# A change to a kernel

A Trainium2 kernel in Tile for eight cores. Each change is traced through the code before it is run; then its result is given, and at the end why.

## The inputs

From the reference program:

~~~python
kernel_name = 'mk_seq_postln_d1_jaxref_r8_e239b9'
~~~

The reference program's inputs, by name, type and shape, before any split over the cores:

~~~text
L0_attn_x: bfloat16 [4, 1024, 128]
L0_attn_W_attn: bfloat16 [384, 128]
L0_attn_b_attn: bfloat16 [384]
L0_attn_W_proj: bfloat16 [128, 128]
L0_attn_b_proj: bfloat16 [128]
L0_ffn_Wr: bfloat16 [128, 8]
L0_ffn_br: bfloat16 [8]
L0_ffn_W1: bfloat16 [8, 128, 512]
L0_ffn_b1: bfloat16 [8, 512]
L0_ffn_W2: bfloat16 [8, 512, 128]
L0_ffn_b2: bfloat16 [8, 128]
~~~

## The kernel

This version passes the check below. Lines that stand in the diff are not repeated here, as marked.

~~~python
import math
from contextlib import ExitStack
import ml_dtypes
import numpy as np
import concourse.bass as bass
import concourse.tile as tile
from concourse import mybir
from concourse.kernels.custom_comms.operand import get_peer_info
from concourse.libnrt import ArmIdentity
F32 = mybir.dt.float32
BF16 = mybir.dt.bfloat16
ALU = mybir.AluOpType
ACTF = mybir.ActivationFunctionType
ENG = mybir.EngineType
PSUM = bass.MemoryType.PSUM
T, C, NH, HD, E, H = 1024, 128, 16, 8, 8, 512
NM = 4
NKB = 8
def input_shard_spec():
    return {"L0_attn_x": (("core_a", "core_b"), None, None)}
def _tables():
    theta = 1.0 / 10000.0 ** (2.0 * np.arange(HD // 2, dtype=np.float32) / HD)
    seq = np.arange(1, T + 1, dtype=np.float32)
    ang = np.einsum("n,d->nd", seq, theta).astype(np.float32)
    ang = np.concatenate([ang, ang], axis=-1)
    f = (np.cos(ang) + np.sin(ang)).astype(np.float32)
    fk = np.tile(f.T, (NH, 1))
    fq = np.stack([fk[:, j::2] for j in range(2)])
    k = np.arange(128)[:, None]
    i = np.arange(64)[None, :]
    tri = np.stack([(2 * i + j >= k) for j in range(2)]).astype(np.float32)
    rmask = np.zeros((128, 4), np.float32)
    for p in range(128):
        rmask[p, (p // HD) % 4] = 1.0
    return (np.ascontiguousarray(fk), np.ascontiguousarray(fq), tri, rmask,
            np.eye(128, dtype=np.float32))
def phys_of_rank(arm, r):
    base = arm.logical - arm.logical % 8
    for k in range(128):
        a = ArmIdentity(k, n=128)
        if a.logical == base + r:
            return a.pa
# ... lines 43 to 48 stand in the diff
    out = outs[0]
    fk_np, fq_np, tri_np, rmask_np, id_np = _tables()
    fk_d = nc.inline_tensor(fk_np, name="fk_tab")
    tri_d = nc.inline_tensor(tri_np.astype(ml_dtypes.bfloat16), name="tri_tab")
    rmask_d = nc.inline_tensor(rmask_np, name="rmask_tab")
    id_d = nc.inline_tensor(id_np, name="id_tab")
    jv = nc.sync.snap(nc.sync.partition_id() & 1)
    with ExitStack() as ctx:
# ... lines 57 to 67 stand in the diff
        wa = C1([128, 3, C], BF16, "wa")
        xq = C1([128, NM, C], BF16, "xq")
        idf = C1([128, 128], F32, "idf")
        fk = C1([128, T], F32, "fk")
        tri = C1([128, 64], BF16, "tri")
        ba = C1([128, 3], BF16, "ba")
        rmask = C1([128, 4], F32, "rmask")
        bv = C1([128, C], BF16, "bv")
        bp = C1([128, C], BF16, "bp")
        wp = C1([128, C], BF16, "wp")
        wr = C1([128, E], BF16, "wr")
        wr0 = C1([128, E], BF16, "wr0")
        w1 = C1([128, E, H], BF16, "w1")
        w1r = C1([128, E, H], BF16, "w1r")
        w2 = C1([128, E, 4, C], BF16, "w2")
        b2p = C1([128, C], BF16, "b2p")
        xv = x_in.rearrange("(m p two) c -> two p m c", two=2, p=128)
        nc.sync.dma_start(out=xk[:, 0:2, :], in_=x_in[0:256, :].rearrange("(k p) c -> p k c", p=128))
        nc.scalar.dma_start(out=wa[:], in_=ins["L0_attn_W_attn"].rearrange("(s o) c -> o s c", s=3))
        nc.sync.dma_start(out=fk[:, 0:256], in_=fk_d[:, 0:256])
        nc.sync.dma_start(out=tri[:], in_=tri_d[bass.ds(jv, 1)].squeeze(0))
        nc.sync.dma_start(out=xk[:, 2:8, :], in_=x_in[256:1024, :].rearrange("(k p) c -> p k c", p=128))
# ... lines 90 to 99 stand in the diff
        kTg = C1([128, 4, T], BF16, "kTg")
        vx = C1([128, NKB, NH, HD + 1], BF16, "vx")
        pd = [C1([128, NH, 128], BF16, f"pd{i}") for i in range(2)]
        x1b = [C1([128, C], BF16, f"x1b{m}") for m in range(NM)]
        x1T = [C1([128, C], F32, f"x1T{m}") for m in range(NM)]
        gT = [C1([128, 128], BF16, f"gT{m}") for m in range(NM)]
        mhalf = C1([128, 1], F32, "mhalf")
        eps = C1([128, 1], F32, "eps")
        land = C1([128, NM, 8, C], BF16, "land")
        nc.vector.memset(zz[:], 0.0)
        for g in range(4):
            nc.vector.memset(kTg[:, g, 0:256], 0.0)
        nc.vector.memset(pd[0][:], 0.0)
        nc.vector.memset(vx[:, 0:2], 1.0)
        nc.gpsimd.memset(idb[:], 1.0)
        nc.gpsimd.affine_select(idb[:], idb[:], [[-1, 128]], ALU.is_equal, 0.0, base=0, channel_multiplier=1)
        with nc.allow_non_contiguous_dma("small bias columns"):
            nc.gpsimd.dma_start(out=ba[:], in_=ins["L0_attn_b_attn"].rearrange("(s o) -> o s", s=3))
        nc.gpsimd.dma_start(out=rmask[:], in_=rmask_d[:, :])
        nc.gpsimd.dma_start(out=bv[:], in_=ins["L0_attn_b_attn"][256:384].partition_broadcast(128))
        for g in range(4):
            nc.gpsimd.memset(kTg[:, g, 256:512], 0.0)
        nc.gpsimd.memset(vx[:, 2:4], 1.0)
        nc.gpsimd.dma_start(out=bp[:], in_=ins["L0_attn_b_proj"][:].partition_broadcast(128))
        nc.gpsimd.dma_start(out=wr[0:127], in_=ins["L0_ffn_Wr"][0:127, :])
        nc.gpsimd.dma_start(out=wr0[:], in_=ins["L0_ffn_Wr"][127, :].partition_broadcast(128))
        nc.gpsimd.dma_start(out=wr[127:128], in_=ins["L0_ffn_br"][:].rearrange("(o e) -> o e", o=1))
        for g in range(4):
            nc.gpsimd.memset(kTg[:, g, 512:1024], 0.0)
        nc.gpsimd.memset(vx[:, 4:8], 1.0)
        nc.gpsimd.memset(b2p[:], 0.0)
        nc.gpsimd.dma_start(out=b2p[0:8, :], in_=ins["L0_ffn_b2"][:, :])
        for t in x1b + x1T:
            nc.gpsimd.memset(t[:], 1.0)
        for t in gT:
            nc.gpsimd.memset(t[:], 0.0)
        nc.gpsimd.memset(mhalf[:], -0.5)
        nc.gpsimd.memset(eps[:], 1e-5)
        nc.gpsimd.memset(pd[1][:], 0.0)
        nc.gpsimd.memset(land[:], 0.0)
        baf = C1([128, 3], F32, "baf")
        wrf = C1([128, E], F32, "wrf")
        wT = C1([128, 3, C], BF16, "wT")
        wpT = C1([128, C], BF16, "wpT")
        xkT = C1([128, T], BF16, "xkT")
        kT = C1([128, T], BF16, "kT")
        qT = C1([128, 512], BF16, "qT")
# ... lines 147 to 432 stand in the diff
                if not r:
                    cc.wait_entry_barrier(synchronizes=[land[:]])
                    tot = sum(bin(get_peer_info(phys_of_rank(arm, s), arm.pa).peer_dma_mask).count("1") for s in range(1, 8))
                for recv, ms in zip(cc.sems, SENDS):
                    if r:
                        info = get_peer_info(arm.pa, tgt)
                        for m in ms:
                            cc.remote_dma(land[:, m, r, :], land[:, m, 0, :], remote_sem=recv,
                                          pid=info.peer_pid, routing_id=info.peer_routing_id,
                                          dma_engine_mask=info.peer_dma_mask)
                    else:
                        cc.wait_inc(recv, tot * len(ms), acquire=[land[:, m, 1:8, :] for m in ms])
        ov = out.rearrange("b (m p j) c -> m p b (j c)", m=NM, j=2)
        for ms in SENDS:
            for k, m in enumerate(ms):
                [nc.sync, nc.scalar][k % 2].dma_start(
                    out=ov[m], in_=land[:, m, :, :].rearrange("p (b j) c -> p b (j c)", j=2))
~~~

## The check

Each version is built for the chip and then run in the instruction-level simulator with its race detector on. The run must end, and the outputs must be finite and agree with the reference within bounds. A version can fail by a data race, a semaphore race, a deadlock, NaN or inf, wrong values, a read of memory that it has not written, or a refusal by the build. The simulator fills memory that was never written with NaN and refuses most reads of bytes that still belong to an earlier tile. Tile gives a tile its slot at its first write; tiles of one tag take their slots in the order in which the code first writes them, while other ready work may be reordered; a deadlock over slots is found when the kernel is built.

## Change 1, to the kernel above

~~~diff
--- before.py
+++ after.py
@@ -43,6 +43,72 @@
     raise AssertionError
 ORDER = (0, 3, 2, 1)
 SENDS = ((0, 3), (2,), (1,))
+class Task:
+    def __init__(self, eng, dur, fn, deps, prio, acq, rel, ready):
+        self.eng, self.dur, self.fn, self.prio, self.acq, self.rel, self.ready = eng, dur, fn, prio, acq, rel, ready
+        self.deps = [d for d in deps if d is not None]
+        self.start = self.end = self.tok = None
+class Sched:
+    WIN = 0.12
+    def __init__(self, tokens, free):
+        self.tokens = {k: [0.0] * n for k, n in tokens.items()}
+        self.free = dict(free)
+        self.tasks = []
+        self.last = None
+    def add(self, eng, dur, fn, deps=(), prio=50.0, acq=(), rel=None, ready=0.0):
+        t = Task(eng, dur, fn, deps, prio, acq, rel, ready)
+        self.tasks.append(t)
+        return t
+    def slot(self, t, at=0.0):
+        c = []
+        for i, k in enumerate(t.acq):
+            if k[0] == "x":
+                if self.last.start is None:
+                    continue
+                k = "s" + k[1:]
+            if self.tokens[k]:
+                c.append((max(min(self.tokens[k]), at), i, k))
+        return min(c) if c else None
+    def est(self, t):
+        e = max(self.free[t.eng], t.ready)
+        for d in t.deps:
+            if d.start is None:
+                return None
+            e = max(e, d.end + (0.13 if d.eng == t.eng == "DVE" else 0.0 if d.eng == t.eng else 0.3 if d.eng == "Pool" else 0.22))
+        if t.acq:
+            best = self.slot(t)
+            if best is None:
+                return None
+            e = max(e, best[0])
+        return e
+    def run(self):
+        left = list(self.tasks)
+        self.tasks = []
+        while left:
+            by = {}
+            for t in left:
+                e = self.est(t)
+                if e is not None:
+                    by.setdefault(t.eng, []).append((e, t))
+            assert by, "no task can run"
+            pick = None
+            for c in by.values():
+                lo = min(e for e, _ in c)
+                e, t = min(((e, t) for e, t in c if e <= lo + self.WIN), key=lambda x: (x[1].prio, x[0]))
+                if pick is None or e < pick[0]:
+                    pick = (e, t)
+            e, t = pick
+            left.remove(t)
+            t.start = e
+            if t.acq:
+                k = self.slot(t, e)[2]
+                self.tokens[k].remove(min(self.tokens[k]))
+                t.tok = k
+            r = t.fn(t)
+            t.end = e + (r if isinstance(r, float) else t.dur)
+            self.free[t.eng] = t.end
+            if t.rel is not None:
+                self.tokens[t.rel.tok].append(t.end + 0.22)
 def kernel(tc, ins, outs):
     nc = tc.nc
     x_in = ins["L0_attn_x"][0]
@@ -57,11 +123,11 @@
         P = lambda name, bufs=1, **kw: ctx.enter_context(tc.tile_pool(name=name, bufs=bufs, **kw))
         cst = P("cst")
         wk = P("wk", 4)
-        pp = P("pp", 8)
-        hbp = P("hbp", 2)
-        ps_s = P("ps_s", 2, space=PSUM)
+        pp = P("pp", 12)
+        hbp = P("hbp", 4)
+        ps_3 = P("ps_3", 1, space=PSUM)
+        ps_2 = P("ps_2", 1, space=PSUM)
         ps_a = P("ps_a", 1, space=PSUM)
-        ps_m = P("ps_m", 1, space=PSUM)
         ps_h = P("ps_h", 2, space=PSUM)
         C1 = lambda shape, dt, name: cst.tile(shape, dt, name=name)
         xk = C1([128, NKB, C], BF16, "xk")
@@ -90,10 +156,10 @@
         nc.sync.dma_start(out=fk[:, 256:1024], in_=fk_d[:, 256:1024])
         nc.sync.dma_start(out=xq[:], in_=xv[bass.ds(jv, 1)].squeeze(0))
         nc.sync.dma_start(out=wp[:], in_=ins["L0_attn_W_proj"][:, :])
+        nc.sync.dma_start(out=idf[:], in_=id_d[:, :])
         nc.sync.dma_start(out=w1[0:127], in_=ins["L0_ffn_W1"][:, 0:127, :].rearrange("e d h -> d e h"))
         nc.sync.dma_start(out=w1r[:], in_=ins["L0_ffn_W1"][:, 127, :].partition_broadcast(128))
         nc.sync.dma_start(out=w1[127:128, :, :], in_=ins["L0_ffn_b1"].rearrange("e (o h) -> o e h", o=1))
-        nc.sync.dma_start(out=idf[:], in_=id_d[:, :])
         nc.sync.dma_start(out=w2[:], in_=ins["L0_ffn_W2"].rearrange("e (p c) d -> p e c d", c=4))
         idb = C1([128, 128], BF16, "idb")
         zz = C1([128, 512], BF16, "zz")
@@ -147,286 +213,362 @@
         qm = C1([128, NM, 4, 128], BF16, "qm")
         xr = C1([128, NM, C], F32, "xr")
         scale = 1.0 / math.sqrt(HD)
-        def fill(warm, n):
+        def warm_up(n):
+            warm = ps_3.tile([128, 512], F32, name="warm", tag="s")
             for _ in range(n):
                 nc.tensor.matmul(warm[:], zz[:, 0:128], zz[:], start=True, stop=True)
-        def keys_T(k0, n, eng):
-            px = ps_h.tile([128, 512], BF16, name="px", tag="h")
+        sc = Sched({"h": 2, "s3": 1, "s2": 1, "acc": 1, "p": 8, "hb": 2},
+                   {"PE": 3.3, "ACT": 2.5, "DVE": 3.0, "Pool": 16.5, "none": 0.0})
+        psum = {"h": ps_h, "s3": ps_3, "s2": ps_2, "acc": ps_a}
+        add = sc.add
+        XA, XB = 3.3, 6.0
+        def ptile(t, shape, dt, name):
+            tag = {"h": "h", "acc": "acc"}.get(t.tok, "s")
+            t.tile = psum[t.tok].tile(shape, dt, name=name, tag=tag)
+            return t.tile
+        def wt_fn(t):
+            pt = ptile(t, [128, 3, C], BF16, "pt")
+            for k in range(3):
+                nc.tensor.transpose(pt[:, k, :], wa[:, k, :], idb[:])
+        t_baf = add("DVE", 0.1, lambda t: nc.vector.tensor_copy(baf[:], ba[:]) and None, prio=0, ready=4.0)
+        t_wt = add("PE", 0.3, wt_fn, prio=0, acq=("h",), ready=3.4)
+        t_w = add("ACT", 0.37, lambda t: nc.scalar.copy(wT[:], t_wt.tile[:]) and None, [t_wt], 0, rel=t_wt)
+        t_x, t_k, t_g, t_v, t_q = {}, {}, {}, {}, {}
+        def keys_T(k0, n, ready, prio):
+            def fn(t):
+                px = ptile(t, [128, 512], BF16, "px")
+                for q in range(n):
+                    nc.tensor.transpose(px[:, q * 128:(q + 1) * 128], xk[:, k0 + q, :], idb[:])
+            a = add("PE", 0.07 * n, fn, prio=prio, acq=("h",), ready=ready)
+            b = add("DVE", 0.07 * n + 0.07, lambda t: nc.vector.tensor_copy(
+                xkT[:, k0 * 128:(k0 + n) * 128], a.tile[:, 0:n * 128]) and None, [a], prio, rel=a)
             for q in range(n):
-                nc.tensor.transpose(px[:, q * 128:(q + 1) * 128], xk[:, k0 + q, :], idb[:])
-            eng(xkT[:, k0 * 128:(k0 + n) * 128], px[:, 0:n * 128])
-        def keys_K(lo, n):
-            pk = ps_h.tile([128, 512], F32, name="pk", tag="h")
-            sl = slice(lo, lo + n)
-            nc.tensor.matmul(pk[:, 0:n], wT[:, 1, :], xkT[:, sl], start=True, stop=True)
-            nc.vector.scalar_tensor_tensor(kT[:, sl], pk[:, 0:n], baf[:, 1:2], fk[:, sl], op0=ALU.add, op1=ALU.mult)
-        def keys_G(lo, n, engs):
-            for g in range(4):
-                r, sl = slice(32 * g, 32 * g + 32), slice(lo, lo + n)
-                engs[g % len(engs)](kTg[r, g, sl], kT[r, sl])
-        def queries(m):
-            pq = ps_h.tile([128, 128], F32, name="pq", tag="h")
-            nc.tensor.matmul(pq[:], wT[:, 0, :], xkT[:, bass.ds(jpe + 256 * m, 128, 2)], start=True, stop=True)
-            nc.vector.scalar_tensor_tensor(qT[:, 128 * m:128 * m + 128], pq[:], baf[:, 0:1],
-                                           fk[:, bass.ds(jdv + 256 * m, 128, 2)], op0=ALU.add, op1=ALU.mult)
-        def q_mask(m, r, eng):
-            o, i = qm[:, m, r, :], qT[:, 128 * m:128 * m + 128]
-            if eng is nc.scalar:
-                nc.scalar.activation(o, i, ACTF.Copy, scale=rmask[:, r:r + 1])
-            else:
-                eng.tensor_scalar(o, i, rmask[:, r:r + 1], None, op0=ALU.mult)
-        def keys_V(k0, n):
-            pv = ps_h.tile([128, 4, C], F32, name="pv", tag="h")
+                t_x[k0 + q] = b
+        def keys_K(k0, n, prio, ready=0.0):
+            w, sl = n * 128, slice(k0 * 128, (k0 + n) * 128)
+            def fn(t):
+                pk = ptile(t, [128, 512], F32, "pk")
+                nc.tensor.matmul(pk[:, 0:w], wT[:, 1, :], xkT[:, sl], start=True, stop=True)
+            a = add("PE", 0.066 * n, fn, [t_w] + [t_x[k0 + q] for q in range(n)], prio, acq=("h",))
+            b = add("DVE", 0.13 * n + 0.13, lambda t: nc.vector.scalar_tensor_tensor(
+                kT[:, sl], a.tile[:, 0:w], baf[:, 1:2], fk[:, sl], op0=ALU.add, op1=ALU.mult) and None,
+                [a, t_baf], prio, rel=a, ready=ready)
+            def gfn(t):
+                for g in range(4):
+                    r = slice(32 * g, 32 * g + 32)
+                    nc.vector.tensor_copy(kTg[r, g, sl], kT[r, sl])
+            c = add("DVE", 0.13 * n + 0.28, gfn, [b], prio)
             for q in range(n):
-                nc.tensor.matmul(pv[:, q, :], xkT[:, (k0 + q) * 128:(k0 + q + 1) * 128], wT[:, 2, :], start=True, stop=True)
-            nc.vector.tensor_tensor(
+                t_k[k0 + q], t_g[k0 + q] = b, c
+        def keys_V(k0, n, prio):
+            def fn(t):
+                pv = ptile(t, [128, 4, C], F32, "pv")
+                for q in range(n):
+                    nc.tensor.matmul(pv[:, q, :], xkT[:, (k0 + q) * 128:(k0 + q + 1) * 128], wT[:, 2, :], start=True, stop=True)
+            a = add("PE", 0.068 * n, fn, [t_w] + [t_x[k0 + q] for q in range(n)], prio, acq=("h",))
+            b = add("DVE", 0.14 * n + 0.07, lambda t: nc.vector.tensor_tensor(
                 vx[:, k0:k0 + n, :, 0:HD],
-                pv[:, 0:n].rearrange("p k (h d) -> p k h d", h=NH),
+                a.tile[:, 0:n].rearrange("p k (h d) -> p k h d", h=NH),
                 bv[:].rearrange("p (h d) -> p h d", h=NH).unsqueeze(1).to_broadcast([128, n, NH, HD]),
-                op=ALU.add)
-        def q_all(m, eng=None):
-            queries(m)
-            for r in range(4):
-                q_mask(m, r, eng or nc.vector)
-        def rest():
-            cp = nc.vector.tensor_copy
-            keys_V(0, 2)
-            yield
-            keys_T(4, 4, cp)
-            yield
-            q_all(3)
-            yield
-            keys_T(2, 2, cp)
-            yield
-            keys_K(256, 256)
-            keys_G(256, 256, [cp, nc.gpsimd.tensor_copy])
-            yield
-            keys_V(2, 2)
-            pt = ps_h.tile([128, C], BF16, name="ptp", tag="h")
-            nc.tensor.transpose(pt[:], wp[:], idb[:])
-            cp(wpT[:], pt[:])
-            nc.gpsimd.tensor_tensor(xr[:], xq[:], bp[:].unsqueeze(1).to_broadcast([128, NM, C]), op=ALU.add)
+                op=ALU.add) and None, [a], prio, rel=a, ready=5.0)
+            for q in range(n):
+                t_v[k0 + q] = b
+        def queries(m, prio, act=False):
+            def fn(t):
+                pq = ptile(t, [128, 128], F32, "pq")
+                nc.tensor.matmul(pq[:], wT[:, 0, :], xkT[:, bass.ds(jpe + 256 * m, 128, 2)], start=True, stop=True)
+            sl = slice(128 * m, 128 * m + 128)
+            a = add("PE", 0.07, fn, [t_w, t_x[2 * m], t_x[2 * m + 1]], prio, acq=("h",))
+            b = add("DVE", 0.26, lambda t: nc.vector.scalar_tensor_tensor(
+                qT[:, sl], a.tile[:], baf[:, 0:1], fk[:, bass.ds(jdv + 256 * m, 128, 2)],
+                op0=ALU.add, op1=ALU.mult) and None, [a, t_baf], prio, rel=a)
+            def mfn(t):
+                for r in range(4):
+                    if act:
+                        nc.scalar.activation(qm[:, m, r, :], qT[:, sl], ACTF.Copy, scale=rmask[:, r:r + 1])
+                    else:
+                        nc.vector.tensor_scalar(qm[:, m, r, :], qT[:, sl], rmask[:, r:r + 1], None, op0=ALU.mult)
+            t_q[m] = add("ACT" if act else "DVE", 1.1 if act else 0.65, mfn, [b], prio)
+        keys_T(0, 2, XA, 0)
+        queries(0, 0, act=True)
+        keys_K(0, 2, 1)
+        keys_V(0, 2, 6)
+        keys_T(4, 4, XB, 2)
+        queries(3, 3)
+        keys_T(2, 2, XB, 4)
+        keys_K(2, 2, 5, ready=7.5)
+        keys_V(2, 2, 6.5)
+        keys_K(4, 4, 7, ready=7.5)
+        keys_V(4, 4, 8)
+        queries(2, 12)
+        queries(1, 13)
+        def wp_fn(t):
+            nc.tensor.transpose(ptile(t, [128, C], BF16, "ptp")[:], wp[:], idb[:])
+        a = add("PE", 0.07, wp_fn, prio=9, acq=("h",), ready=9.0)
+        t_wp = add("DVE", 0.13, lambda t, a=a: nc.vector.tensor_copy(wpT[:], a.tile[:]) and None, [a], 9, rel=a)
+        t_xr = add("Pool", 1.1, lambda t: nc.gpsimd.tensor_tensor(
+            xr[:], xq[:], bp[:].unsqueeze(1).to_broadcast([128, NM, C]), op=ALU.add) and None, prio=1, ready=9.0)
+        def wr_fn(t):
             nc.gpsimd.tensor_copy(wrf[:], wr[:])
             nc.gpsimd.tensor_tensor(wrf[0:127], wr[0:127], wr0[0:127], op=ALU.subtract)
-            yield
-            keys_K(512, 512)
-            yield
-            keys_G(512, 512, [cp, nc.gpsimd.tensor_copy])
-            yield
-            keys_V(4, 4)
-            yield
-            q_all(2)
-            yield
-            q_all(1)
-            yield
+        t_wr = add("Pool", 0.4, wr_fn, prio=2, ready=15.0)
+        t_w1 = [add("DVE", 0.34, lambda t, e=e: nc.vector.tensor_tensor(
+            w1[0:127, e, :], w1[0:127, e, :], w1r[0:127, e, :], op=ALU.subtract) and None, prio=34, ready=17.0)
+            for e in range(E)]
+        items = []
+        for n, m in enumerate(ORDER):
+            kbs = [0, 1, 2, 3, 6, 7, 4, 5] if n == 1 else [2 * m, 2 * m + 1] + list(range(2 * m))
+            for kb in kbs:
+                items += [(n, m, kb, g) for g in ((0, 2) if kb == 2 * m + 1 else range(4))]
+        bursts, i = [], 0
+        while i < len(items):
+            k = 2 if len(bursts) % 2 else 3
+            bursts.append(items[i:i + k])
+            i += k
+        is_half = lambda it: it[2] == 2 * it[1] + 1
+        def runs(burst):
+            r, k = [], 0
+            key = lambda it: (it[0], is_half(it))
+            while k < len(burst):
+                l = k
+                while l < len(burst) and key(burst[l]) == key(burst[k]):
+                    l += 1
+                r.append((k, l))
+                k = l
+            return r
+        accs, nleft, t_av = {}, {m: 0 for m in ORDER}, {m: [] for m in ORDER}
+        prev_s, prev_e, half_av = None, None, {}
+        for i, burst in enumerate(bursts):
+            rows32 = len(burst) == 3 and not any(map(is_half, burst))
+            def s_fn(t, burst=burst, rows32=rows32):
+                s = ptile(t, [128, 3 if t.tok == "s3" else 2, 512], F32, "s")
+                for k, (n, m, kb, g) in enumerate(burst):
+                    ks = slice(kb * 128, (kb + 1) * 128)
+                    if is_half(burst[k]):
+                        for gi in range(2):
+                            nc.tensor.matmul(s[:, k, 256 * gi:256 * gi + 256].rearrange("p (r q) -> p r q", r=4),
+                                             kTg[:, g + gi, ks], qm[:, m, :, 64:128], start=True, stop=True)
+                    elif rows32:
+                        rows = slice(32 * g, 32 * g + 32)
+                        nc.tensor.matmul(s[:, k, :].rearrange("p (r q) -> p r q", r=4), kT[rows, ks], qm[rows, m, :, :],
+                                         start=True, stop=True, tile_position=(32 * g, 0))
+                    else:
+                        nc.tensor.matmul(s[:, k, :].rearrange("p (r q) -> p r q", r=4), kTg[:, g, ks], qm[:, m, :, :],
+                                         start=True, stop=True)
+            deps = [prev_s] + [(t_k if rows32 else t_g)[it[2]] for it in burst] + [t_q[it[1]] for it in burst]
+            ts = prev_s = add("PE", 0.48 if rows32 else 0.265 * len(burst), s_fn, deps, 20 + i * 0.01, acq=("s2" if i % 2 else "s3",))
+            rr = runs(burst)
+            ph = {}
+            for ri, (k0, k1) in enumerate(rr):
+                n, m, kb, g0 = burst[k0]
+                half, nk = is_half(burst[k0]), k1 - k0
+                lastrun = ri == len(rr) - 1
+                if half:
+                    o = pd[n % 2][:, 4 * g0:4 * g0 + 8 * nk, 64:128]
+                    def e_fn(t, o=o, ts=ts, k0=k0, k1=k1):
+                        nc.scalar.activation(o, ts.tile[:, k0:k1, :].rearrange("p k (h q) -> p (k h) q", q=64), ACTF.Exp, scale=scale)
+                    te = add("ACT", 0.427 * nk + 0.05, e_fn, [ts, prev_e] + half_av.get((n - 2), []), 20 + i * 0.01, rel=ts if lastrun else None)
+                    prev_e = te
+                    tm = add("DVE", 0.27 * nk + 0.07, lambda t, o=o, nk=nk: nc.vector.tensor_tensor(
+                        o, o, tri[:].unsqueeze(1).to_broadcast([128, 8 * nk, 64]), op=ALU.mult) and None, [te], 18)
+                    tms = [tm]
+                else:
+                    def e_fn(t, ts=ts, k0=k0, k1=k1, ph=ph):
+                        if "p" not in ph:
+                            ph["p"] = pp.tile([128, 12, 128], BF16, name="p")
+                        nc.scalar.activation(ph["p"][:, 4 * k0:4 * k1, :], ts.tile[:, k0:k1, :].rearrange("p k (r q) -> p (k r) q", r=4),
+                                             ACTF.Exp, scale=scale)
+                    te = add("ACT", 0.427 * nk + 0.05, e_fn, [ts, prev_e], 20 + i * 0.01, rel=ts if lastrun else None)
+                    prev_e = te
+                    dk = [k for k in range(k0, k1) if burst[k][2] == 2 * m]
+                    tms = [te]
+                    if dk:
+                        dve = n in (0, NM - 1)
+                        def m_fn(t, ph=ph, dk=dk, dve=dve):
+                            o = ph["p"][:, 4 * dk[0]:4 * dk[-1] + 4, 0:64]
+                            (nc.vector if dve else nc.gpsimd).tensor_tensor(
+                                o, o, tri[:].unsqueeze(1).to_broadcast([128, 4 * len(dk), 64]), op=ALU.mult)
+                        tms = [add("DVE" if dve else "Pool", (0.135 if dve else 0.51) * len(dk) + 0.09, m_fn, [te], 18)]
+                nleft[m] += 1
+                def av_fn(t, burst=burst, k0=k0, k1=k1, ph=ph, n=n, m=m, half=half):
+                    first = m not in accs
+                    if first:
+                        accs[m] = ps_a.tile([128, NH, HD + 1], F32, name="acc", tag="acc")
+                    nleft[m] -= 1
+                    for k in range(k0, k1):
+                        kb, g = burst[k][2], burst[k][3]
+                        for hh in range(8 if half else 4):
+                            h = 4 * g + hh
+                            nc.tensor.matmul(accs[m][:, h, :], pd[n % 2][:, h, :] if half else ph["p"][:, 4 * k + hh, :], vx[:, kb, h, :],
+                                             start=(first and k == k0 and hh == 0), stop=nleft[m] == 0, skip_group_check=True)
+                ta = add("PE", 0.025 * nk * (8 if half else 4), av_fn,
+                         tms + [t_v[burst[k][2]] for k in range(k0, k1)] + t_av[m][:1], 25 + i * 0.01,
+                         acq=() if t_av[m] else ("acc",))
+                t_av[m].append(ta)
+                if half:
+                    half_av.setdefault(n, []).append(ta)
+        W = lambda shape, dt, name: wk.tile(shape, dt, name=name)
+        s_last = prev_s
+        t_fin, mo_tiles, n_out = {}, {}, {m: 0 for m in ORDER}
+        def post(n, m):
+            d = {}
+            cp = 10 + n * 0.1 if n < NM - 1 else 9.0
+            final = n == NM - 1
+            def y_fn(t):
+                rec = W([128, NH, 1], F32, "rec")
+                nc.vector.reciprocal(rec[:], accs[m][:, :, HD:HD + 1])
+                d["y"] = W([128, NH, HD], BF16, "y")
+                nc.vector.tensor_tensor(d["y"][:], accs[m][:, :, 0:HD], rec[:].to_broadcast([128, NH, HD]), op=ALU.mult)
+            ty = add("DVE", 0.5, y_fn, t_av[m], cp, rel=t_av[m][0])
+            def yp_fn(t):
+                nc.tensor.transpose(ptile(t, [128, 128], BF16, "yp")[:], d["y"][:].rearrange("p h d -> p (h d)"), idb[:])
+            a = add("PE", 0.07, yp_fn, [ty], cp, acq=("h",))
+            def yT_fn(t, a=a):
+                d["yT"] = W([128, 128], BF16, "yT")
+                nc.vector.tensor_copy(d["yT"][:], a.tile[:])
+            b = add("DVE", 0.13, yT_fn, [a], cp, rel=a)
+            def zp_fn(t):
+                nc.tensor.matmul(ptile(t, [128, C], F32, "zp")[:], d["yT"][:], wpT[:], start=True, stop=True)
+            a = add("PE", 0.07, zp_fn, [b, t_wp], cp, acq=("h",))
+            def z_fn(t, a=a):
+                d["z"] = W([128, C], F32, "z")
+                nc.vector.tensor_tensor(d["z"][:], a.tile[:], xr[:, m, :], op=ALU.add)
+            b = add("DVE", 0.2, z_fn, [a, t_xr], cp, rel=a)
+            def st_fn(key, zk):
+                def fn(t):
+                    st = W([128, 6], F32, "st")
+                    nc.vector.bn_stats(st[:], d[zk][:])
+                    d["mv" + key] = W([128, 2], F32, "mv")
+                    nc.vector.bn_aggr(d["mv" + key][:], st[:])
+                    if key == "1" or not final:
+                        d["ve"] = W([128, 1], F32, "ve")
+                        nc.vector.tensor_scalar(d["ve"][:], d["mv" + key][:, 1:2], 1e-5, None, op0=ALU.add)
+                return fn
+            def pow_fn(t):
+                d["rs"] = W([128, 1], F32, "rs")
+                nc.gpsimd.tensor_tensor(d["rs"][:], d["ve"][:], mhalf[:], op=ALU.pow)
+            b = add("DVE", 0.6, st_fn("1", "z"), [b], cp)
+            b = add("Pool", 0.51, pow_fn, [b], cp)
+            def x1_fn(t):
+                d["x1"] = W([128, C], F32, "x1")
+                nc.vector.tensor_scalar(d["x1"][:], d["z"][:], d["mv1"][:, 0:1], d["rs"][:], op0=ALU.subtract, op1=ALU.mult)
+            tx1 = add("DVE", 0.26, x1_fn, [b], cp)
+            tx1b = add("Pool", 0.23, lambda t: nc.gpsimd.tensor_copy(x1b[m][:, 0:127], d["x1"][:, 0:127]) and None, [tx1], cp + 0.05)
+            def xp_fn(t):
+                nc.tensor.transpose(ptile(t, [128, C], F32, "xp")[:], d["x1"][:], idf[:])
+            a = add("PE", 0.14, xp_fn, [tx1], cp, acq=("h",))
+            b = add("DVE", 0.2, lambda t, a=a: nc.vector.tensor_copy(x1T[m][0:127], a.tile[0:127]) and None, [a], cp, rel=a)
+            def lp_fn(t):
+                nc.tensor.matmul(ptile(t, [128, E], F32, "lp")[:], x1T[m][:], wrf[:], start=True, stop=True)
+            a = add("PE", 0.15, lp_fn, [b, t_wr], cp, acq=("h",))
+            def mx_fn(t, a=a):
+                d["top"] = W([128, 8], F32, "top")
+                nc.vector.max(d["top"][:], a.tile[:])
+                d["nm"] = W([128, 1], F32, "nm")
+                nc.vector.tensor_scalar(d["nm"][:], d["top"][:, 0:1], -1.0, None, op0=ALU.mult)
+            b = add("DVE", 0.28, mx_fn, [a], cp)
+            def ex_fn(t, a=a):
+                d["ex"] = W([128, E], F32, "ex")
+                nc.scalar.activation(d["ex"][:], a.tile[:], ACTF.Exp, bias=d["nm"][:])
+                if final:
+                    sd0 = W([128, 1], F32, "sd0")
+                    nc.scalar.activation(sd0[:], eps[:], ACTF.Sqrt)
+            b = add("ACT", 1.5 if final else 0.15, ex_fn, [b], cp)
+            def em_fn(t, a=a):
+                d["em"] = W([128, E, 1], BF16, "em")
+                d["sm"] = W([128, 1], F32, "sm")
+                nc.vector.scalar_tensor_tensor(d["em"][:, :, 0], a.tile[:], d["top"][:, 1:2], d["ex"][:], op0=ALU.is_ge, op1=ALU.mult, accum_out=d["sm"][:])
+            tem = add("DVE", 0.14, em_fn, [b], cp, rel=a)
+            def rsm_fn(t):
+                d["rsm"] = W([128, 1], F32, "rsm")
+                nc.vector.reciprocal(d["rsm"][:], d["sm"][:])
+            trs = add("DVE", 0.07, rsm_fn, [tem], 30)
+            def gt_fn(t):
+                nc.tensor.matmul(ptile(t, [8, 128], F32, "gtp")[:], d["em"][:, :, 0], idb[:], start=True, stop=True)
+            ag = add("PE", 0.07, gt_fn, [tem], 30, acq=("h",))
+            tgt = add("DVE", 0.2, lambda t: nc.vector.tensor_copy(gT[m][0:8, :], ag.tile[:]) and None, [ag], 30, rel=ag)
+            txg = []
+            for hf in range(2):
+                def D_fn(t, hf=hf):
+                    if hf == 0:
+                        d["D"] = W([128, E, 128], BF16, "D")
+                        d["xg"] = W([128, E, 128], BF16, "xg")
+                    es = slice(4 * hf, 4 * hf + 4)
+                    nc.gpsimd.affine_select(d["D"][:, es], d["em"][:, es].to_broadcast([128, 4, 128]), [[0, 4], [-1, 128]],
+                                            ALU.is_equal, 0.0, base=0, channel_multiplier=1)
+                tD = add("Pool", 0.58, D_fn, [tem], cp + 0.01 * hf)
+                def gp_fn(t, hf=hf):
+                    nc.tensor.matmul(ptile(t, [128, 4, 128], F32, "gp")[:], x1b[m][:], d["D"][:, 4 * hf:4 * hf + 4, :], start=True, stop=True)
+                a = add("PE", 0.27, gp_fn, [tD, tx1b], cp, acq=("h",))
+                useact = final and hf == 1
+                def xg_fn(t, a=a, hf=hf, useact=useact):
+                    (nc.scalar.copy if useact else nc.vector.tensor_copy)(d["xg"][:, 4 * hf:4 * hf + 4, :], a.tile[:])
+                txg.append(add("ACT" if useact else "DVE", 0.48 if useact else 0.6, xg_fn, [a], cp, rel=a))
+            touts, trel = [], []
+            tmo = None
             for e in range(E):
-                nc.vector.tensor_tensor(w1[0:127, e, :], w1[0:127, e, :], w1r[0:127, e, :], op=ALU.subtract)
-                yield
-        def rstd(mv):
-            ve = wk.tile([128, 1], F32, name="ve")
-            nc.vector.tensor_scalar(ve[:], mv[:, 1:2], 1e-5, None, op0=ALU.add)
-            rs = wk.tile([128, 1], F32, name="rs")
-            nc.gpsimd.tensor_tensor(rs[:], ve[:], mhalf[:], op=ALU.pow)
-            return rs
-        def stats(z):
-            st = wk.tile([128, 6], F32, name="st")
-            nc.vector.bn_stats(st[:], z[:])
-            mv = wk.tile([128, 2], F32, name="mv")
-            nc.vector.bn_aggr(mv[:], st[:])
-            return mv
-        tail = [False]
-        busy_mo = [None]
-        moe_active = [False]
-        flip = [0]
-        def post(m, acc):
-            rec = wk.tile([128, NH, 1], F32, name="rec")
-            nc.vector.reciprocal(rec[:], acc[:, :, HD:HD + 1])
-            y = wk.tile([128, NH, HD], BF16, name="y")
-            nc.vector.tensor_tensor(y[:], acc[:, :, 0:HD], rec[:].to_broadcast([128, NH, HD]), op=ALU.mult)
-            yield
-            yp = ps_h.tile([128, 128], BF16, name="yp", tag="h")
-            nc.tensor.transpose(yp[:], y[:].rearrange("p h d -> p (h d)"), idb[:])
-            yT = wk.tile([128, 128], BF16, name="yT")
-            nc.vector.tensor_copy(yT[:], yp[:])
-            yield
-            zp = ps_h.tile([128, C], F32, name="zp", tag="h")
-            nc.tensor.matmul(zp[:], yT[:], wpT[:], start=True, stop=True)
-            z = wk.tile([128, C], F32, name="z")
-            nc.vector.tensor_tensor(z[:], zp[:], xr[:, m, :], op=ALU.add)
-            mv = stats(z)
-            rs = rstd(mv)
-            yield
-            yield
-            x1 = wk.tile([128, C], F32, name="x1")
-            nc.vector.tensor_scalar(x1[:], z[:], mv[:, 0:1], rs[:], op0=ALU.subtract, op1=ALU.mult)
-            nc.gpsimd.tensor_copy(x1b[m][:, 0:127], x1[:, 0:127])
-            yield
-            xp = ps_h.tile([128, C], F32, name="xp", tag="h")
-            nc.tensor.transpose(xp[:], x1[:], idf[:])
-            nc.vector.tensor_copy(x1T[m][0:127], xp[0:127])
-            yield
-            lp = ps_h.tile([128, E], F32, name="lp", tag="h")
-            nc.tensor.matmul(lp[:], x1T[m][:], wrf[:], start=True, stop=True)
-            lg = lp
-            top = wk.tile([128, 8], F32, name="top")
-            nc.vector.max(top[:], lg[:])
-            nm = wk.tile([128, 1], F32, name="nm")
-            nc.vector.tensor_scalar(nm[:], top[:, 0:1], -1.0, None, op0=ALU.mult)
-            yield
-            ex = wk.tile([128, E], F32, name="ex")
-            nc.scalar.activation(ex[:], lg[:], ACTF.Exp, bias=nm[:])
-            if m == ORDER[-1]:
-                sd0 = wk.tile([128, 1], F32, name="sd0")
-                nc.scalar.activation(sd0[:], eps[:], ACTF.Sqrt)
-            yield
-            em = wk.tile([128, E, 1], BF16, name="em")
-            sm = wk.tile([128, 1], F32, name="sm")
-            nc.vector.scalar_tensor_tensor(em[:, :, 0], lg[:], top[:, 1:2], ex[:], op0=ALU.is_ge, op1=ALU.mult, accum_out=sm[:])
-            D = wk.tile([128, E, 128], BF16, name="D")
-            for a in range(2):
-                nc.gpsimd.affine_select(D[:, 4 * a:4 * a + 4], em[:, 4 * a:4 * a + 4].to_broadcast([128, 4, 128]), [[0, 4], [-1, 128]],
-                                        ALU.is_equal, 0.0, base=0, channel_multiplier=1)
-            rsm = wk.tile([128, 1], F32, name="rsm")
-            nc.vector.reciprocal(rsm[:], sm[:])
-            yield
-            yield
-            xg = wk.tile([128, E, 128], BF16, name="xg")
-            for a in range(2):
-                gp_ = ps_h.tile([128, 4, 128], F32, name="gp_", tag="h")
-                nc.tensor.matmul(gp_[:], x1b[m][:], D[:, a * 4:(a + 1) * 4, :], start=True, stop=True)
-                (nc.scalar.copy if tail[0] and a else nc.vector.tensor_copy)(xg[:, a * 4:(a + 1) * 4, :], gp_[:])
-                yield
-            gp_ = ps_h.tile([8, 128], F32, name="gtp", tag="h")
-            nc.tensor.matmul(gp_[:], em[:, :, 0], idb[:], start=True, stop=True)
-            nc.vector.tensor_copy(gT[m][0:8, :], gp_[:])
-            yield
-            while busy_mo[0] is not None:
-                yield
-            busy_mo[0] = m
-            moe_active[0] = True
-            hbs = hbp.tile([128, E, 4, 128], BF16, name="hbs")
-            mo, pend, e = None, [], 0
-            def hidden(hp, e):
-                for c in range(4):
-                    nc.tensor.matmul(hp[:, c, :], w1[:, e, :].rearrange("p (q c) -> p c q", c=4)[:, c, :], xg[:, e, :], start=True, stop=True)
-            def outs_mm(es):
-                for e in es:
+                def hid_fn(t, e=e):
+                    if "hbs" not in d:
+                        d["hbs"] = hbp.tile([128, E, 4, 128], BF16, name="hbs")
+                    hp = ptile(t, [128, 4, 128], F32, "hp")
                     for c in range(4):
-                        nc.tensor.matmul(mo[:], hbs[:, e, c, :], w2[:, e, c, :], start=(e == 0 and c == 0), stop=(e == E - 1 and c == 3))
+                        nc.tensor.matmul(hp[:, c, :], w1[:, e, :].rearrange("p (q c) -> p c q", c=4)[:, c, :], d["xg"][:, e, :], start=True, stop=True)
+                intail = n >= NM - 2
+                a = add("PE", 0.27, hid_fn, [txg[e // 4], t_w1[e]], 40 + n, acq=("h", "x3", "x2") if intail else ("h",))
+                def relu_fn(t, a=a, e=e):
+                    if t.eng == "ACT":
+                        nc.scalar.activation(d["hbs"][:, e], a.tile[:], ACTF.Relu)
+                    else:
+                        nc.vector.tensor_scalar(d["hbs"][:, e], a.tile[:], 0.0, None, op0=ALU.max)
+                act = (final and e % 2) or (n == NM - 2 and e % 2 and e > 3)
+                b = add("ACT" if act else "DVE", 0.48 if act else 0.6, relu_fn, [a], 35 + n, rel=a)
+                trel.append(b)
+            gate = trel[3]
+            for e in range(E):
+                def out_fn(t, e=e):
+                    if m not in mo_tiles:
+                        mo_tiles[m] = ptile(t, [128, C], F32, "mo")
+                    mo = mo_tiles[m]
+                    for c in range(4):
+                        first = n_out[m] == 0
+                        n_out[m] += 1
+                        nc.tensor.matmul(mo[:], d["hbs"][:, e, c, :], w2[:, e, c, :], start=first, stop=n_out[m] == 33)
                     if e == 0:
-                        nc.tensor.matmul(mo[:], gT[m][:], b2p[:], start=False, stop=False)
-            while e < E:
-                n = 2 if tail[0] and e < E - 1 else 1
-                if n == 2:
-                    hp = ps_s.tile([128, 2, 4, 128], F32, name="hp", tag="s")
-                    for k in range(2):
-                        hidden(hp[:, k], e + k)
-                    nc.vector.tensor_scalar(hbs[:, e], hp[:, 0], 0.0, None, op0=ALU.max)
-                    nc.scalar.activation(hbs[:, e + 1], hp[:, 1], ACTF.Relu)
+                        n_out[m] += 1
+                        nc.tensor.matmul(mo[:], gT[m][:], b2p[:], start=False, stop=n_out[m] == 33)
+                if tmo is None:
+                    tmo = add("PE", 0.34, out_fn, [trel[0], tgt, gate], 38 + n, acq=("h",), ready=19.5)
+                    touts.append(tmo)
                 else:
-                    hp = ps_h.tile([128, 4, 128], F32, name="hp", tag="h")
-                    hidden(hp, e)
-                    nc.vector.tensor_scalar(hbs[:, e], hp[:], 0.0, None, op0=ALU.max)
-                if mo is None:
-                    mo = ps_m.tile([128, C], F32, name="mo", tag="mo")
-                outs_mm(pend)
-                pend = list(range(e, e + n))
-                e += n
-                yield
-            outs_mm(pend)
-            moe_active[0] = False
-            z2 = wk.tile([128, C], F32, name="z2")
-            nc.vector.scalar_tensor_tensor(z2[:], mo[:], rsm[:], x1[:], op0=ALU.mult, op1=ALU.add)
-            busy_mo[0] = None
-            mv2 = stats(z2)
-            if m != ORDER[-1]:
-                rs2 = rstd(mv2)
+                    touts.append(add("PE", 0.27, out_fn, [trel[e], tmo], 38 + n))
+            def z2_fn(t):
+                d["z2"] = W([128, C], F32, "z2")
+                nc.vector.scalar_tensor_tensor(d["z2"][:], mo_tiles[m][:], d["rsm"][:], d["x1"][:], op0=ALU.mult, op1=ALU.add)
+            b = add("DVE", 0.26, z2_fn, touts + [trs], 9, rel=tmo)
+            b = add("DVE", 0.6 if not final else 0.5, st_fn("2", "z2"), [b], 9)
+            if not final:
+                b = add("Pool", 0.51, pow_fn, [b], 9.5)
             else:
-                sd = wk.tile([128, 1], F32, name="sd")
-                nc.scalar.activation(sd[:], mv2[:, 1:2], ACTF.Sqrt, bias=eps[:])
-                rs2 = wk.tile([128, 1], F32, name="rs2")
-                nc.vector.reciprocal(rs2[:], sd[:])
-            yield
-            yield
-            nc.vector.tensor_scalar(land[:, m, 0, :], z2[:], mv2[:, 0:1], rs2[:], op0=ALU.subtract, op1=ALU.mult)
+                def sd_fn(t):
+                    d["sd"] = W([128, 1], F32, "sd")
+                    nc.scalar.activation(d["sd"][:], d["mv2"][:, 1:2], ACTF.Sqrt, bias=eps[:])
+                b = add("ACT", 0.2, sd_fn, [b], 9)
+                def rc_fn(t):
+                    d["rs"] = W([128, 1], F32, "rs")
+                    nc.vector.reciprocal(d["rs"][:], d["sd"][:])
+                b = add("DVE", 0.07, rc_fn, [b], 9)
+            t_fin[m] = add("DVE", 0.26, lambda t: nc.vector.tensor_scalar(
+                land[:, m, 0, :], d["z2"][:], d["mv2"][:, 0:1], d["rs"][:], op0=ALU.subtract, op1=ALU.mult) and None, [b], 9)
+        for n, m in enumerate(ORDER):
+            post(n, m)
+        sc.last = s_last
         coll = tc.collective(replica_groups=[list(range(8))], shared_outs=[land[:, :, 1:8, :]], sems=len(SENDS))
         with coll as cc:
             with tc.manual_schedule(engines={ENG.PE, ENG.Activation, ENG.DVE, ENG.Pool}):
                 jpe = nc.tensor.snap(nc.tensor.partition_id() & 1)
                 jdv = nc.vector.snap(nc.vector.partition_id() & 1)
-                warm = ps_s.tile([128, 512], F32, name="warm", tag="s")
-                fill(warm, 4)
-                nc.vector.tensor_copy(baf[:], ba[:])
-                pt = ps_h.tile([128, 3, C], BF16, name="pt", tag="h")
-                for s in range(3):
-                    nc.tensor.transpose(pt[:, s, :], wa[:, s, :], idb[:])
-                nc.scalar.copy(wT[:], pt[:])
-                keys_T(0, 2, nc.vector.tensor_copy)
-                queries(0)
-                keys_K(0, 256)
-                fill(warm, 3)
-                for r in range(4):
-                    q_mask(0, r, nc.scalar)
-                keys_G(0, 256, [nc.vector.tensor_copy])
-                halves = []
-                for n, m in enumerate(ORDER):
-                    kbs = [0, 1, 2, 3, 6, 7, 4, 5] if n == 1 else [2 * m, 2 * m + 1] + list(range(2 * m))
-                    for i, kb in enumerate(kbs):
-                        for gp in range(2):
-                            halves.append((n, m, kb, gp, i == 0 and gp == 0, i == len(kbs) - 1 and gp == 1))
-                accs = {}
-                gens = [rest()]
-                avq = []
-                def av(item):
-                    (n, m, kb, gp, first, last), p = item
-                    if first:
-                        accs[m] = ps_a.tile([128, NH, HD + 1], F32, name="acc", tag="acc")
-                    acc = accs[m]
-                    for hh in range(8):
-                        h = gp * 8 + hh
-                        nc.tensor.matmul(acc[:, h, :], p[:, hh, :], vx[:, kb, h, :],
-                                         start=(first and hh == 0), stop=last, skip_group_check=True)
-                    if last:
-                        gens.append(post(m, acc))
-                        next(gens[-1])
-                def step():
-                    for g in list(gens):
-                        try:
-                            next(g)
-                        except StopIteration:
-                            gens.remove(g)
-                for i, hs in enumerate(halves):
-                    n, m, kb, gp, first, last = hs
-                    half = kb == 2 * m + 1
-                    nq = 64 if half else 128
-                    q0 = 128 - nq
-                    s = ps_s.tile([128, 2, 512], F32, name="s", tag="s")
-                    again = 2 if n >= 1 and not moe_active[0] and not half else 1
-                    for gi in [0] * again + [1]:
-                        nc.tensor.matmul(
-                            s[:, gi, 0:4 * nq].rearrange("p (r q) -> p r q", r=4),
-                            kTg[:, gp * 2 + gi, kb * 128:(kb + 1) * 128], qm[:, m, :, q0:128],
-                            start=True, stop=True)
-                    p = pd[n % 2][:, 8 * gp:8 * gp + 8, :] if half else pp.tile([128, 8, 128], BF16, name="p")
-                    nc.scalar.activation(
-                        p[:, :, q0:128].rearrange("p (g r) q -> p g r q", g=2),
-                        s[:, :, 0:4 * nq].rearrange("p g (r q) -> p g r q", r=4), ACTF.Exp, scale=scale)
-                    lag = 2
-                    if kb >= 2 * m:
-                        dve = half or n in (0, NM - 1)
-                        sl = p[:, :, q0:q0 + 64]
-                        (nc.vector if dve else nc.gpsimd).tensor_tensor(
-                            sl, sl, tri[:].unsqueeze(1).to_broadcast([128, 8, 64]), op=ALU.mult)
-                        lag = 2 if dve else 4
-                    avq.append((i + lag, (hs, p)))
-                    while avq and avq[0][0] <= i:
-                        av(avq.pop(0)[1])
-                    step()
-                while avq:
-                    av(avq.pop(0)[1])
-                tail[0] = True
-                while gens:
-                    step()
+                warm_up(4)
+                sc.run()
             for arm in tc.SwitchCoreId([ENG.Pool], n=128):
                 r = arm.logical % 8
                 tgt = phys_of_rank(arm, 0)
~~~

### Trace

1. The diff, in order.
- Adds `Task` and `Sched`, a build-time list scheduler in plain Python.
- Pools: `pp` 8→12, `hbp` 2→4, `ps_s`/`ps_m` removed, `ps_3` and `ps_2` added (1 buffer each); `ps_a` 1 and `ps_h` 2 remain.
- The `idf` load moves before the `w1` loads on the SP queue.
- Every generator becomes tasks: keys, queries, values, scores, exp, AV, `post`.
- Tokens: h 2, s3 1, s2 1, acc 1. The main body becomes `warm_up(4)` and `sc.run()`.

2. PSUM space. `ps_3` tag "s" holds `[128,3,512]` F32, 3 banks. `ps_2` tag "s" holds 2 banks. `ps_a` holds 16·9·4 = 576 bytes, 1 bank. `ps_h` holds 2 banks. The total is 8, exactly what the Trainium skill's PSUM page gives. `warm` shares `ps_3` tag "s", so the slot stays at 3 banks.

3. SBUF growth. `pp`: `[128,12,128]` BF16 is 3072 bytes × 12 = 36864, from 2048 × 8 = 16384, so +20480. `hbp`: 8·4·128·2 = 8192 bytes, +16384. Constants in bytes: xk 2048, wa 768, xq 1024, idf 512, fk 4096, tri 128, bv, bp, wp 256 each, w1 8192, w1r 8192, w2 8192, b2p 256, idb 256, zz 1024, kTg 8192, vx 8·16·9·2 = 2304, pd 8192, x1b 1024, x1T 2048, gT 1024, land 8192, wT 768, wpT 256, xkT 2048, kT 2048, qT 1024, qm 4096, xr 2048, and small ones: about 80 KB. `wk` at 4 buffers: D and xg 2048 each, y and yT 256, z, x1, z2 512, about 20 small tags padded to at most 128: under 9 KB × 4 = 36 KB. With 36.9 + 32.8 the sum is near 186 KB against about 208 KiB. It fits.

4. Token release against real slots. Is the next tile's first write emitted after the previous tile's last reader? `run` picks a task only when `est` is not None; a token is appended only when the releasing task has run `fn`. So the emission of a reuse follows the emission of the release. The "h" releases: `lp` is read by max, ex and em, with `rel=a` on em, the last. The run order is a valid program order, each task emitted after its dependencies. Under `manual_schedule` the order emitted on each engine is kept, and Tile inserts the waits; no slot cycle can arise if every reader of a tile precedes its successor's first write.

5. `a` closures. `def fn` in `keys_T` returns None and closes over its own local `a`. In `post`, `a` is rebound often, but readers bind `a=a`. `yp_fn` and others use `t`. At top level, `wp_fn`'s reader binds `a=a`. The `keys_K` lambda uses a function-local `a`. `t_wt.tile` is set at run. For `ts.tile`, `s_fn` is bound; `e_fn` binds `ts=ts`. `av_fn` does bind burst, k0, k1, ph, n, m, half. `gt_fn` uses d of that `post` call. `tmo` is only read at build. Closed.

6. `wk` tiles, 4 buffers per tag, with four blocks n = 0..3. Tags used once per block: fine. `st`, `mv`, `ve`, `rs` are used twice: 7 or 8 allocations on 4 slots. A later block's `mv` takes the slot of the fifth-earlier one. Could that have a reader still to come? `mv1` of block 0 is read by x1, `mv2` by t_fin. The fifth mv is written while the first must be unread for a fault. The outer priority `cp` for stats1 is 10+ (9.0 in the last block); z2 at 9. The blocks' AV phases finish in turn: acc has one slot, and the four mv1 come one per block, each consumed soon after by x1 (prio `cp`). The order is at most mv1(0), mv1(1), mv2(0).. each consumed within a pow of about 0.5. Five outstanding would be needed, and each is outstanding about 1.5; closed on the durations.

7. `hbs`: 4 slots, four blocks. `p`: 12 slots. Bursts total: full items per block: n=0 m=0: 4+2 = 6; m=3: 8 kbs, kb 7 half: 28+2 = 30; m=2: 22; m=1: 14; sum 72. Bursts alternate 3, 2: 72 = 14·5 + 2 → 29 bursts. Is `p` limited by a token? Token "p" is declared with 8, but no task acquires it. So the Python model does not limit `p`. If an exp that makes a new `p` is emitted while the AVs of 12 earlier `p` tiles are not yet emitted, then a slot is needed whose reader follows in program order: a possible deadlock at the build.

8. Can AVs lag 12 bursts? AV priority is 25+, scores 20+. PE chooses within a 0.12 window by priority, otherwise earliest estimate. Scores wait on the s3/s2 token, released at exp end + 0.22. ACT takes about 1.33 for 3, 0.9 for 2; PE needs about 0.5–0.8 per burst of scores. So PE idles and AV with an early estimate is taken. AV is blocked only by `t_v` (keys_V early), mask, `acc`. The `acc` token: block 1's first AV waits for `ty`, DVE at prio 10, at which time DVE is loaded. Lag is a few µs, about 4 bursts. V for kb 4,5 at prio 8; `t_v` ready by about 12. Block 0 has two bursts plus; block 1 kbs start at 0..3. kb 6, 7 need keys_V(4,4). Queueing of 12 bursts is about 13 µs; unlikely. The acc order: AVs of block 1 after the first depend on `t_av[m][:1]`.

9. Is the first AV executed the one holding `acc`? `t_av[m]` empty means the first created acquires; the rest depend on it. `accs` set there, `first` true. Start is on k==k0, hh==0: clears the whole bank's bits, all quadrants (128 rows); other heads overwrite where clear. That agrees with the skill's PSUM page. `nleft` counts runs per m; stop at zero. Could block 2's first AV take `acc` before block 1's? It depends on its exp, and the exps are chained by `prev_e`; block 1's first exp is earlier but its AV might wait on a Pool mask (block 1 has m=3; kbs start at 0, so no mask on the first burst). Block 2, m=2, starts with diagonal kb 4. Block 2's AV cannot precede, since block 1's is ready long before.

10. Half bursts and `runs`. The key is (n, half); a run mixes kbs. In a run with the half flag, items are g=0 and g=2 with `o = pd[...][4*g0 : 4*g0+8*nk]`: g0=0,nk=2 gives 0:16; g0=2,nk=1 gives 8:16. For (n,half) runs kb is unique. Score half writes s[:,k,0:256] for g, 256:512 for g+1; as heads 4g..4g+7 at 64: matches `(h q)`. Correct. The h mapping: g group rows 32g, r masks (p//8)%4: head 4g+r. Correct.
Full-run `dk` slices `4*dk[0]:4*dk[-1]+4`: contiguous since kb=2m items are consecutive. `kb == 2*m` for the mask covers columns 0:64; the right half of kb=2m is all valid. Block n=1, kbs 6,7,4,5: fine.

11. `pd` reuse: block n and n+2 share pd. `half_av.get(n-2)` is a dep, and the list was filled when n−2's bursts were created. Good; columns 0:64 of pd stay zero from memset.

12. `rows32` bursts: `kT[rows, ks]` with K=32, tile_position `(32*g, 0)`, writing s[:,k,:], a distinct bank per k. The skill says different row tiles may not access the same bank at once; each item of a burst has its own bank of the 3. Consecutive `ps_3` bursts reuse a bank only after exp. Operand base 32g: 0/32/64/96, legal. The right operand qm[rows, m] `[32,4,128]` = 512 columns. The masks zero other heads within the 32 rows. Right values. `len(burst)==3` always uses s3; the final 2-burst (index 28, even) may have 3 or fewer: 14 pairs take 70 items, index 28 takes 2, token s3. Fine.

13. A three-bank ACT read: `ts.tile[:, k0:k1, :]` 1536 columns through `rearrange("p k (r q) -> p (k r) q")`; k stride 512 = 4·128, mergeable; for half 8·64 = 512. The skill's advanced page says multiple banks may be read by one instruction.

14. hp in tail: acq ("h","x3","x2"). `slot` maps "x3"→"s3" if `self.last.start` is set. `tok` = "s3", `ptile` makes `[128,4,128]` under tag "s". `last` is the last score task, so no later score claims s; good. Tokens released with `rel=a`, t.rel.tok correct. `ptile` in tail: tag dict `get` gives "s". Fine.

15. `mo` on "h": held from tmo until z2, with only two h tokens. Deadlock in Python? Two blocks' `tmo` could hold both h tokens while their remaining outs need `trel[e]`, whose hids need h. `gate = trel[3]`; hids 4..7 need h. If block 0 and 1 both hold, and scores are unfinished, hid (n<2) has only "h": then `assert by` fires only if nothing else runs. Would block 1's tmo start before block 0's z2? Block 1 is 30 items, about 15 µs long; block 0's MoE (from 19.5 onwards, `ready`) might lag: w1 at 17. Block 1's attention ends about 8+14 = 22, its post chain 6 µs, so gate at about 30; block 0's MoE takes 8·0.6 DVE plus and would be over. Blocks 2 and 3 may use x tokens. Block 1 with 2: hids of 2 have x after last. Spacing seems safe, since priority 35+n favours the earlier block.

16. The mo group: `start=first`, stop at 33; 32 + 1 = 33. `out_fn` order: only tmo (e=0) first. `first` then bias increments. Good. gT copy is a dep of tmo.

17. Missing dependencies only misestimate time, since Tile tracks the data, as long as program order puts writers first and every reader before the next write of its buffer or slot. `hid` needs xg[e//4] and w1[e]: listed. `xr` in t_xr. `wrf` in t_wr. `rsm` trs. `x1` by z2: follows. `t_q` scores: yes. `rows32` uses kT from t_k. `gp` needs `tx1b`: listed. `lp` reads x1T row 127, preset to 1. `t_baf`: listed for K and Q. `xg_fn` hf=1 needs d["xg"] made in `D_fn` hf=0; tD 1 has prio cp+0.01, same Pool, equal estimate, so hf=0 goes first. `d["rs"]` reuse: x1 reads it before pow 2 writes the key. `d["ve"]` likewise.

18. Operand legality: `tensor_tensor` pow on Pool reads SBUF only. `em_fn` has one PSUM input `a.tile`, rest SBUF. `D_fn` is Pool on SBUF. DVE bf16 PSUM transposes are reads. `kTg` copies use the same start partition.

19. Weighing: no certain fault stands. The riskiest item is the un-tokened `p` ring of 12, closed by PE idling behind the `s` token, with AV emitted a few bursts behind; next is the two-`h` token holding by `mo`, closed by `gate` and the priority by block. The forecast is a pass, with residual risk of a slot deadlock.

Verdict before the run: it passes the check (chance of passing: 72 in 100).

### Result

The version passed the check.

## Why change 1 passed

A near version deadlocked:

~~~text
concourse.bass_interp.DeadlockException: Deadlock detected!
Tile hbs_1119 (needed by I-1129, InstTensorScalarPtr from kernel.py::522) is waiting for a slot of tag 'hbs' (without tag= or offset=, a tile's tag is its name) of pool 'hbp' (bufs=2); all of that tag's slots are held by hbs_1088, hbs_865.
Tile hp_1139 (needed by I-1140, InstMatmult from kernel.py::515) is waiting for a slot of tag 's' of pool 'ps_3' (bufs=1); all of that tag's slots are held by hp_1120.
If the tiles on a line above must be live at the same time, raise bufs= for their tag or give some of them another tag.
[cut]
~~~

From that version to this one:

~~~diff
--- before.py
+++ after.py
@@ -124,6 +124,6 @@
         cst = P("cst")
         wk = P("wk", 4)
-        pp = P("pp", 8)
-        hbp = P("hbp", 2)
+        pp = P("pp", 12)
+        hbp = P("hbp", 4)
         ps_3 = P("ps_3", 1, space=PSUM)
         ps_2 = P("ps_2", 1, space=PSUM)
~~~

The place most likely to break is `hbs`. Each `post` call makes one tile under `"hbs" not in d`, first writes it in `relu_fn` and last reads it in `out_fn`. `Sched` declares `"hb": 2`, but no task has that token in `acq`, so the emitted order may start another block's `hbs` before earlier blocks' `out_fn` matmuls. What keeps it right is `hbp = P("hbp", 4)`: `ORDER` has four blocks, so four tiles never reuse a slot.

The near version had `P("hbp", 2)`. Its message shows `hbs_1119` waiting while `hbs_1088` and `hbs_865` hold both slots, and `hp_1139` waiting for the `ps_3` slot that `hp_1120` holds. Likely the blocked relu was the reader of `hp_1120`, and the holders' remaining `out_fn` matmuls stood behind the `hp_1139` matmul in PE's fixed order; the message does not name that pair or the blocks. The deadlock came at build, so no program existed.

The rule comes from the message and the code: under `manual_schedule`, a tile may reuse a slot only if the holder's last reader is not queued behind the wait. The same diff raises `pp` from 8 to 12; its unacquired `"p": 8` token is the same kind of gap, but the message does not mention it. No run with either pool change alone is shown.

On a chip. No chip run of this version is shown, and a pass in the simulator leaves that open.

The trace in hindsight. The forecast was right. Step 7 decided it: "`hbs`: 4 slots, four blocks". It did not remark that token `"hb"` is never acquired, and step 19 put the main risk on `p` instead.

Step 6 is false: "the fifth-earlier one". With 4 slots, the fifth `mv` takes the slot of one of the four before it. Step 3 is false: "about 20 small tags". The code has 13: rec, st, mv, ve, rs, top, nm, ex, sd0, em, sm, rsm, sd. Step 5 is false on `keys_T`: the lambda of `b` closes over `a`, while `fn` does not use it. Step 1's list of tokens leaves out `"p": 8` and `"hb": 2`. None of these alters the outcome.

Steps 6, 8, 9 and 15 rest on guessed timings. The pass settles that the built order has no slot cycle on `p`, `wk` or `h`; it does not confirm the lags.

To carry over. When a hand-made scheduler fixes the engine order, check for each pool tag whether some task really acquires a token declared for it; if none does, compare `bufs` with the number of tiles made, as with four `hbs` tiles against 2 or 4 slots.
